# A change to a kernel

A Trainium2 kernel in raw Bass. Each change is traced through the code before it is run; then its result is given, and at the end why.

## The inputs

From the reference program:

~~~python
kernel_name = 'mk_gnn_resnorm_d2_gnn_r8_b892a2'
~~~

The reference program's inputs, by name, type and shape:

~~~text
x: float32 [12500, 32]
src: int32 [200000]
dst: int32 [200000]
edge_attr_3: float32 [200000, 3]
edge_attr_32: float32 [200000, 32]
edge_attr_4: float32 [200000, 4]
edge_weight: float32 [200000]
L0_gnn_W1: float32 [32, 64]
L0_gnn_b1: float32 [64]
L0_gnn_W2: float32 [64, 256]
L0_gnn_b2: float32 [256]
L0_gnn_si_w0: float32 [8, 8]
L0_gnn_si_w1: float32 [8, 8]
L1_gnn_w1: float32 [1, 64]
L1_gnn_b1: float32 [64]
L1_gnn_w2: float32 [64, 384]
L1_gnn_b2: float32 [384]
~~~

## The kernel

This version passes the check below. Parts that the changes do not touch are left out, as marked.

~~~python
from contextlib import ExitStack
from math import pi, sqrt
import numpy as np
import concourse.bass as bass
from concourse import mybir
F32, BF16, I32 = mybir.dt.float32, mybir.dt.bfloat16, mybir.dt.int32
ALU = mybir.AluOpType
ACT = mybir.ActivationFunctionType
AX_X = mybir.AxisListType.X
P = 128
N_NODES, N_EDGES = 12500, 200000
MUL, FEAT = 8, 32
HID = 64
TILES = 16
CHUNK = TILES * P
RING = 2
CHUNKS = -(-N_EDGES // (CHUNK * RING)) * RING
ROUNDS = CHUNKS // RING
EDGES = CHUNKS * CHUNK
SETS = 4
SET = CHUNK // SETS
GROUP_TILES = 4
GROUPS = TILES // GROUP_TILES
N_GROUPS = CHUNKS * GROUPS
GROUP = GROUP_TILES * P
BLOCKS = -(-N_NODES // P)
PASSES_ALL = BLOCKS
FAR = float(4 * BLOCKS * P)
SELF_CHUNKS = -(-BLOCKS // 4)
LN_EPS = 1e-5
MM = MUL * MUL
W_PATHS, PATHS = (4, 7), (6, 7)
HALF_TILES = (4, 2)
HALVES = tuple(TILES // h for h in HALF_TILES)
PLAN = TILES + 2 * GROUPS
PE_TILES = ((0, 8), (0, 9))
PE_HALVES = tuple(-(-PE_TILES[n][1] // HALF_TILES[n]) for n in range(2))
DVE_SUMS = (((8, 12), (12, 16)), ((9, 12), (12, 16)))
GEO = (4, 9)
FRAME_PARTS = 4
PART_TILES = CHUNKS * TILES // FRAME_PARTS
# ... lines 42 to 51 left out
class Steps:
    def __init__(self, eng, sem, base=0):
        self.eng, self.sem, self.base, self.n = eng, sem, base, 0
    def done(self, instruction):
        instruction.then_inc(self.sem, 1)
        self.n += 1
        return self.n
    def need(self, n):
        self.eng.wait_ge(self.sem, self.base + n)
BODY_STEPS, PROLOGUE_STEPS, TAIL_STEPS = (9, 10), (6, 7), (10, 12)
def build(nc, x, x_nodes, x_self, src, dst, dst_rows, sh, feat, rel, dist, identity, w1_0, b1_0, w2_0, si, w1_1, b1_1,
          w2_1, out):
    x1 = nc.dram_tensor("x1_rows", [BLOCKS * P, FEAT], F32).ap()
    frame_dram = nc.dram_tensor("frames", [P, CHUNKS * TILES * GEO[1]], F32).ap()
    off_dram = nc.dram_tensor("window_offsets", [N_GROUPS], I32).ap()
    rem_dram = nc.dram_tensor("window_remainders", [N_GROUPS], F32).ap()
    with ExitStack() as ctx:
        def sb(name, shape, dt=F32):
            return ctx.enter_context(nc.sbuf_tensor(name, shape, dt))
        def psum(name, shape, dt=F32):
            return ctx.enter_context(nc.psum_tensor(name, shape, dt))
        def sem(name):
            return ctx.enter_context(nc.semaphore(name))
        def slots(make):
            return [make(z) for z in range(RING)]
        table = sb("table", [P, BLOCKS + 1, FEAT])
        plan0 = sb("plan0", [P, CHUNKS, PLAN])
        plan = sb("plan", [P, CHUNKS, PLAN])
# ... lines 80 to 109 left out
        rem_f = sb("rem_f", [P, 4])
        src_sb = slots(lambda z: sb(f"src{z}", [P, TILES], I32))
        geo_sb = slots(lambda z: sb(f"geo{z}", [P, TILES * max(GEO)]))
        mlp_sb = slots(lambda z: sb(f"mlp{z}", [P, CHUNK]))
        rows = slots(lambda z: sb(f"rows{z}", [P, TILES, FEAT]))
        hidden = sb("hidden", [P, RING, CHUNK])
        plan_sb = slots(lambda z: sb(f"slot_plan{z}", [P, PLAN]))
        gap = sb("gap", [P, TILES, P], BF16)
        onehot = slots(lambda z: sb(f"onehot{z}", [P, TILES, P], BF16))
        last_part = slots(lambda z: sb(f"last_part{z}", [P, TILES, FEAT], BF16))
        q_sb = slots(lambda z: sb(f"q{z}", [P, TILES * PATHS[1] * MUL]))
        split = slots(lambda z: sb(f"split{z}", [P, GROUPS, 2 * FEAT]))
        msg = slots(lambda z: sb(f"msg{z}", [P, TILES, FEAT]))
        rest = slots(lambda z: sb(f"rest{z}", [P, TILES, FEAT]))
        prod = sb("prod", [P, TILES * PATHS[1] * MM])
        sums = sb("sums", [P, TILES * PATHS[1] * MUL])
        t_a = sb("t_a", [P, TILES * 9 * MUL])
        t_b = sb("t_b", [P, TILES * 9 * MUL])
# ... lines 128 to 130 left out
        acc = slots(lambda z: psum(f"acc{z}", [P, 512]))
# ... lines 132 to 157 left out
        class LayerSemaphores:
            def __init__(self, n):
                self.per_chunk = []
                def ring(name, count=1):
                    made = slots(lambda z: sem(f"l{n}_{name}{z}"))
                    self.per_chunk += [(semaphore, count) for semaphore in made]
                    return made
                self.src_loaded = ring("src_loaded", 16)
# ... lines 166 to 178 left out
                self.sums_copied = ring("sums_copied")
                self.messages_ready = ring("messages_ready")
                self.rest_ready = ring("rest_ready")
                self.parts_ready = ring("parts_ready")
                self.onehot_ready = ring("onehot_ready")
                self.scattered = ring("scattered")
                self.windows_split = ring("windows_split")
                self.dve_body = sem(f"l{n}_dve_body")
                self.dve_prologue = sem(f"l{n}_dve_prologue")
                self.dve_tail = sem(f"l{n}_dve_tail")
                self.act_steps = sem(f"l{n}_act_steps")
        layers = [LayerSemaphores(0), LayerSemaphores(1)]
        def upper(ap):
            return ap.bitcast(BF16)[:, :, 1::2]
        def products(n):
            if n == 0:
                return prod[:, 0:TILES * 6 * MM].rearrange("p (i h t c) -> p i h t c", i=MUL, h=2, t=TILES)
            return prod[:].rearrange("p (i h t c) -> p i h t c", i=MUL, h=1, t=TILES)
        def sums_by_half(n):
            h = 2 - n
            return sums[:, 0:TILES * PATHS[n] * MUL].rearrange("p (h t c) -> p h t c", h=h, t=TILES)
        block = ctx.enter_context(nc.Block())
        def passes(eng):
            eng.wait_ge(windows_known, 1)
            return eng.value_load(passes_i[0:1, 0:1], min_val=1, max_val=PASSES_ALL)
        def round_of(eng, j, i):
            return eng.snap(j * ROUNDS + (i + 1))
        def next_chunk(z, r):
            return 1 - z, r + z
        @block.sync
        def _(sp):
# ... lines 210 to 221 left out
            for s in layers:
                for semaphore, count in s.per_chunk:
                    sp.sem_inc(semaphore, count)
            sp.dma_start(rel_sb[:], rel).then_inc(loaded["rel"], 16)
            def stream(n, count):
# ... lines 227 to 257 left out
        def _(pool):
            nc.gpsimd.iota(iota[:], pattern=[[1, P]], base=0, channel_multiplier=0,
                           allow_small_or_imprecise_dtypes=True)
            nc.gpsimd.iota(iota_p[:], pattern=[[0, 1]], base=0, channel_multiplier=1,
                           allow_small_or_imprecise_dtypes=True).then_inc(iota_ready, 1)
            pool.wait_ge(iota_ready, 1)
            nc.gpsimd.memset(hidden[HID:P, :, :], 0.0).then_inc(hidden_filled, 1)
# ... lines 265 to 270 left out
            def gather(n, z, r):
                s = layers[n]
                pool.wait_ge(s.rows_read[z], r)
                pool.wait_ge(s.rows_copied[z], r)
                pool.wait_ge(s.src_loaded[z], r * 16 + 16)
                pool.sem_inc(gather_turns, 1)
                table_rows = x if n == 0 else x1
                for t in range(TILES):
                    nc.gpsimd.indirect_dma_start(
                        out=rows[z][:, t, :], out_offset=None, in_=table_rows,
                        in_offset=bass.IndirectOffsetOnAxis(ap=src_sb[z][:, t:t + 1], axis=0),
                    ).then_inc(s.rows_gathered[z], 16)
            def reset_counts(n, r):
                s = layers[n]
                for z in range(RING):
                    pool.wait_ge(s.rows_read[z], r + 1)
                    pool.wait_ge(s.rows_copied[z], r + 1)
                pool.sem_inc(gather_turns, 1)
                pool.inc_swdge_sem(s.rows_gathered, [ROUNDS * 16 * TILES] * RING, mode="sub")
                pool.sem_inc(s.counts_reset, 1)
            def gather_all(n, count):
                with pool.Fori(0, count) as j:
                    with pool.Fori(0, ROUNDS) as i:
                        r = round_of(pool, j, i)
                        for z in range(RING):
                            gather(n, z, r)
                    reset_counts(n, round_of(pool, j, ROUNDS - 1))
# ... lines 298 to 304 left out
        def _(act):
            def spread_windows():
                act.wait_ge(windows_known, 1)
                act.dma_start(rem_dram.rearrange("(r c) -> r c", c=4), rem_f[0:N_GROUPS // 4, :]
                             ).then_inc(windows_stored, 16)
                act.dma_start(off_dram.rearrange("(r c) -> r c", c=4), off_i[0:N_GROUPS // 4, :]
                             ).then_inc(windows_stored, 16)
                act.wait_ge(windows_stored, 32)
                act.dma_start(rem_sb[:], rem_dram.unsqueeze(0).broadcast_to([P, N_GROUPS])).then_inc(loaded["rem"], 16)
                act.dma_start(offs0[:, GROUPS:], off_dram.unsqueeze(0)).then_inc(loaded["offs"], 16)
            def store_frames():
                act.wait_ge(lengths_squared, 1)
                lengths = work[:, 0:CHUNKS * TILES]
                nc.scalar.activation(lengths, lengths, ACT.Sqrt).then_inc(lengths_ready, 1)
                for part in range(FRAME_PARTS):
                    cols = PART_TILES * GEO[1]
                    act.wait_ge(frames_ready, part + 1)
                    act.dma_start(frame_dram[:, part * cols:(part + 1) * cols],
                                  prod[:, part % 2 * cols:part % 2 * cols + cols]).then_inc(frames_stored[part % 2], 16)
            def hide(n, z, r, half):
                s = layers[n]
                c0 = half * 2 * SET
                if half == 0:
                    act.wait_ge(s.weights_ready[z], r * HALVES[n])
                if n == 0:
                    act.wait_ge(s.hidden_summed[z], r * 2 + half + 1)
                    nc.scalar.activation(hidden[0:HID, z, c0:c0 + SET], hps[0:HID, :], ACT.Relu,
                                         bias=b1_sb[0:HID, 0:1])
                    nc.scalar.activation(hidden[0:HID, z, c0 + SET:c0 + 2 * SET], hps[HID:P, :], ACT.Relu,
                                         bias=b1_sb[HID:P, 0:1]).then_inc(s.hidden_ready[z], 1)
                else:
                    if half == 0:
                        act.wait_ge(s.mlp_loaded[z], r * 16 + 16)
                    nc.scalar.activation(hidden[0:HID, z, c0:c0 + 2 * SET], mlp_sb[z][0:HID, c0:c0 + 2 * SET],
                                         ACT.Relu, bias=b1_sb[0:HID, 1:2], scale=w1c_sb[:, 0:1]
                                         ).then_inc(s.hidden_ready[z], 1)
            def load_geo(n, k, z, r):
                s = layers[n]
                act.wait_ge(s.geo_used[z], r)
                if n == 0:
                    act.dma_start(geo_sb[z][:, 0:TILES * GEO[0]], sh[bass.ds(k, 1)].rearrange("k p c -> p (k c)")
                                  ).then_inc(s.geo_loaded[z], 16)
                else:
                    act.dma_start(geo_sb[z][:], frame_dram[:, bass.ds(k * (TILES * GEO[1]), TILES * GEO[1])]
                                  ).then_inc(s.geo_loaded[z], 16)
            def copy_rows(n, i, z, r):
                s = layers[n]
                act.wait_ge(s.weights_used[z], r * HALVES[n])
                act.wait_ge(s.rows_gathered[z], i * (16 * TILES) + 16 * TILES)
                s_ = rows[z][:, :, 0:MUL]
                if n == 0:
                    qa = q_sb[z][:, 0:TILES * 3 * MUL].rearrange("p (t a i) -> p t a i", t=TILES, a=3)
                    nc.scalar.activation(qa[:, :, 2, :], s_, ACT.Copy).then_inc(s.rows_copied[z], 1)
                else:
                    q = q_sb[z][:].rearrange("p (t a i) -> p t a i", t=TILES, i=MUL)
                    nc.scalar.activation(q[:, :, 0, :], s_, ACT.Copy)
                    nc.scalar.activation(q[:, :, 2, :], s_, ACT.Copy).then_inc(s.rows_copied[z], 1)
            def complete_q(z, r):
                s = layers[1]
                q = q_sb[z][:].rearrange("p (t a i) -> p t a i", t=TILES, i=MUL)
                act.wait_ge(s.rows_read[z], r + 1)
                nc.scalar.activation(q[:, :, 1, :], q[:, :, 3, :], ACT.Copy).then_inc(s.q_completed[z], 1)
            def copy_plan(n, k, z, r, steps):
                act.wait_ge(layers[n].windows_split[z], r)
                steps.done(nc.scalar.activation(plan_sb[z][:], plan[:, bass.ds(k, 1), :].rearrange("p k c -> p (k c)"),
                                                ACT.Copy))
            def distances(n, z, r, half, steps):
                s = layers[n]
                if half == 0:
                    steps.need(steps.n)
                    act.wait_ge(s.onehot_ready[1 - z], r + z)
                for t in range(half * TILES // 2, (half + 1) * TILES // 2):
                    ins = nc.scalar.activation(gap[:, t, :], iota[:], ACT.Abs, bias=plan_sb[z][:, t:t + 1])
                steps.done(ins)
            def one_hots(n, z, steps):
                s = layers[n]
                for half in range(2):
                    steps.need(steps.n - 1 + half)
                    t0, t1 = half * TILES // 2, (half + 1) * TILES // 2
                    ins = nc.scalar.activation(onehot[z][:, t0:t1, :], gap[:, t0:t1, :], ACT.Relu, scale=-1.0, bias=1.0)
                ins.then_inc(s.onehot_ready[z], 1)
            def copy_sums(n, z, r):
                s = layers[n]
                a, b = PE_TILES[n]
                cols = (b - a) * PATHS[n] * MUL
                act.wait_ge(s.products_summed[z], r + 1)
                nc.scalar.activation(sums_by_half(n)[:, :, a:b, :],
                                     red[:, 0:cols].rearrange("p (h t c) -> p h t c", h=2 - n, t=b - a), ACT.Copy
                                     ).then_inc(s.sums_copied[z], 1)
            def split_windows(n, z, r):
                s = layers[n]
                act.wait_ge(s.scattered[z], r + 1)
                for g in range(GROUPS):
                    for w in range(2):
                        ins = nc.scalar.activation(split[z][:, g, w * FEAT:(w + 1) * FEAT],
                                                   acc[z][:, g * FEAT:(g + 1) * FEAT], ACT.Identity,
                                                   scale=plan_sb[z][:, TILES + g * 2 + w:TILES + g * 2 + w + 1])
                ins.then_inc(s.windows_split[z], 1)
            def loop(n, count):
                s = layers[n]
                def body(i, z, r, last, steps):
                    k = i * RING + z
                    z1, r1 = next_chunk(z, r)
                    tail = last and z == RING - 1
                    if not tail:
                        copy_plan(n, k + 1, z1, r1, steps)
                        if n == 0:
                            copy_rows(n, i + z, z1, r1)
                        distances(n, z1, r1, 0, steps)
                    if not last:
                        load_geo(n, k + RING, z, r + 1)
                    if not tail:
                        distances(n, z1, r1, 1, steps)
                        if n == 0:
                            one_hots(n, z1, steps)
                    if not last:
                        hide(n, z, r + 1, 0)
                        if n == 1:
                            hide(n, z, r + 1, 1)
                    if n == 1:
                        if not tail:
                            one_hots(n, z1, steps)
                        if not last:
                            copy_rows(n, i + 1, z, r + 1)
                    if n == 0:
                        split_windows(n, z, r)
                        if not last:
                            hide(n, z, r + 1, 1)
                    if n == 1 and not last:
                        complete_q(z, r + 1)
                    if not tail:
                        copy_sums(n, z1, r1)
                    if n == 1:
                        split_windows(n, z, r)
                with act.Fori(0, count) as j:
                    r0 = round_of(act, j, 0)
                    steps = Steps(act, s.act_steps, (r0 - 1) * (RING * 3))
                    act.wait_ge(s.counts_reset, j + 1)
                    for z in range(RING):
                        load_geo(n, z, z, r0)
                    for z in range(RING):
                        for half in range(2):
                            hide(n, z, r0, half)
                    act.wait_ge(windows_moved, (0 if n == 0 else count + 1) + j + 1)
                    copy_plan(n, 0, 0, r0, steps)
                    copy_rows(n, 0, 0, r0)
                    if n == 1:
                        complete_q(0, r0)
                    for half in range(2):
                        distances(n, 0, r0, half, steps)
                    one_hots(n, 0, steps)
                    if n == 1:
                        copy_rows(n, 0, 1, r0)
                    copy_sums(n, 0, r0)
                    if n == 1:
                        complete_q(1, r0)
                    with act.Fori(0, ROUNDS - 1) as i:
# ... lines 462 to 469 left out
            def deviations(n):
                act.wait_ge(var_ready, n + 1)
                nc.scalar.activation(node_b[:], node_a[:], ACT.Sqrt, scale=1.0 / FEAT, bias=eps[:, 0:1]
                                     ).then_inc(std_ready, 1)
# ... lines 474 to 487 left out
        def _(pe):
            pe.wait_ge(loaded["self"], 32)
            for r in range(-(-SELF_CHUNKS // 4)):
                if r >= 4:
                    pe.wait_ge(self_added, r - 3)
                for c in range(4 * r, min(4 * r + 4, SELF_CHUNKS)):
                    col = (r % 4) * 512 + (c % 4) * P
                    ins = nc.tensor.matmul(wps[:, col:col + P], xs[:, c, :], si_sb[:], start=True, stop=True)
                ins.then_inc(self_ready, 1)
            def sum_hidden(n, z, r, half):
                s = layers[n]
                if half == 0:
                    pe.wait_ge(s.mlp_loaded[z], r * 16 + 16)
                    pe.wait_ge(s.hidden_ready[1 - z], (r + z) * 2)
                else:
                    pe.wait_ge(s.hidden_ready[z], r * 2 + 1)
                nc.tensor.matmul(hps[:], w1_sb[:, half, :], mlp_sb[z][:, 0:SET], start=True, stop=True
                                 ).then_inc(s.hidden_summed[z], 1)
            def weigh(n, z, r, halves, first=False):
                s = layers[n]
                H, T = HALVES[n], HALF_TILES[n]
                w2 = w2_sb[n][:].rearrange("p a c -> p (a c)")
                for q in halves:
                    if q == 0 or q == H // 2:
                        pe.wait_ge(s.hidden_ready[z], r * 2 + (1 if q == 0 else 2))
                    if q >= 2:
                        pe.wait_ge(s.weights_used[z], r * H + (q - 1))
                    elif first:
                        pe.wait_ge(s.weights_used[1 - z], r * H)
                    else:
                        pe.wait_ge(s.weights_used[1 - z], (r + z) * H + (q - 1))
                    for t in range(T):
                        col = (q % 2) * 1024 + t * (1024 // T)
                        e0 = (q * T + t) * P
                        ins = nc.tensor.matmul(wps[:, col:col + W_PATHS[n] * MM], hidden[:, z, e0:e0 + P], w2,
                                               start=True, stop=True)
                    ins.then_inc(s.weights_ready[z], 1)
            def sum_products(n, z, r):
                s = layers[n]
                a, b = PE_TILES[n]
                cols = (b - a) * PATHS[n] * MUL
                pr = products(n)
                pe.wait_ge(s.weights_used[z], r * HALVES[n] + PE_HALVES[n])
                pe.wait_ge(s.sums_copied[1 - z], r + z)
                for i in range(MUL):
                    ins = nc.tensor.matmul(red[:, 0:cols], ident[:], pr[:, i, :, a:b, :], start=(i == 0),
                                           stop=(i == MUL - 1))
                ins.then_inc(s.products_summed[z], 1)
            def scatter(n, z, r):
                s = layers[n]
                pe.wait_ge(s.onehot_ready[z], r + 1)
                pe.wait_ge(s.parts_ready[z], r + 1)
                pe.wait_ge(s.windows_split[z], r)
                cut = (upper(msg[z][:]), upper(rest[z][:]), last_part[z][:])
                for t in range(TILES):
                    g, tg = divmod(t, GROUP_TILES)
                    for part in range(3):
                        ins = nc.tensor.matmul(acc[z][:, g * FEAT:(g + 1) * FEAT], onehot[z][:, t, :],
                                               cut[part][:, t, :], start=(tg == 0 and part == 0),
                                               stop=(tg == GROUP_TILES - 1 and part == 2))
                ins.then_inc(s.scattered[z], 1)
            def loop(n, count):
                H = HALVES[n]
                def body(z, r, last):
                    z1, r1 = next_chunk(z, r)
                    if last and z == RING - 1:
                        scatter(n, z, r)
                        return
                    if n == 0:
                        weigh(n, z1, r1, range(2, H))
                        if not last:
                            sum_hidden(n, z, r + 1, 0)
                        scatter(n, z, r)
                        if not last:
                            sum_hidden(n, z, r + 1, 1)
                        sum_products(n, z1, r1)
                        if not last:
                            weigh(n, z, r + 1, (0, 1))
                    else:
                        weigh(n, z1, r1, range(2, H - 2))
                        sum_products(n, z1, r1)
                        weigh(n, z1, r1, range(H - 2, H))
                        if not last:
                            weigh(n, z, r + 1, (0, 1))
                        scatter(n, z, r)
                with pe.Fori(0, count) as j:
                    r0 = round_of(pe, j, 0)
                    if n == 0:
                        for half in range(2):
                            sum_hidden(n, 0, r0, half)
                    weigh(n, 0, r0, (0, 1), True)
                    if n == 0:
                        for half in range(2):
                            sum_hidden(n, 1, r0, half)
                    weigh(n, 0, r0, range(2, H))
                    sum_products(n, 0, r0)
                    weigh(n, 1, r0, (0, 1))
                    with pe.Fori(0, ROUNDS - 1) as i:
                        r = round_of(pe, j, i)
                        for z in range(RING):
                            body(z, r, False)
                    r = round_of(pe, j, ROUNDS - 1)
                    for z in range(RING):
                        body(z, r, True)
            pe.wait_ge(loaded["weights"], 64)
            pe.wait_ge(consts_ready, 1)
            pe.wait_ge(w2_scaled, 1)
            pe.wait_ge(hidden_filled, 2)
            count = passes(pe)
            loop(0, count)
            loop(1, count)
        @block.vector
        def _(dve):
            st = Steps(dve, setup_steps)
            def chain(instruction):
                st.need(st.done(instruction))
            ROWS = N_GROUPS // 4
# ... lines 605 to 662 left out
            def by_chunk(ap):
                return ap.rearrange("p (k t) -> p k t", t=TILES)
# ... lines 665 to 720 left out
            def vec_im(ap):
                return ap.rearrange("p t (i m) -> p t i m", m=3)
            def vec_mi(ap):
                return ap.rearrange("p t (i m) -> p t m i", m=3)
            def q_a(z):
                return q_sb[z][:, 0:TILES * 3 * MUL].rearrange("p (t a i) -> p t a i", t=TILES, a=3)
            def q_b(z):
                return q_sb[z][:, TILES * 3 * MUL:TILES * 6 * MUL].rearrange("p (t m i) -> p t m i", t=TILES, m=3)
            def q_all(z):
                return q_sb[z][:].rearrange("p (t a i) -> p t a i", t=TILES, i=MUL)
            def harmonics(z):
                return geo_sb[z][:, 0:TILES * GEO[0]].rearrange("p (t c) -> p t c", c=GEO[0])
            def frames(z):
                return geo_sb[z][:].rearrange("p (t f m) -> p t f m", t=TILES, m=3)
            def sums_of(n, half=0):
                return sums_by_half(n)[:, half].rearrange("p t (a o) -> p t a o", o=MUL)
            def multiply(n, z, r, q):
                s = layers[n]
                T = HALF_TILES[n]
                t0 = q * T
                C = PATHS[n] * MM
                w = wps[:, (q % 2) * 1024:(q % 2) * 1024 + 1024].rearrange("p (t c) -> p t c", t=T)
                pr = products(n)
                dve.wait_ge(s.weights_ready[z], r * HALVES[n] + q + 1)
                if n == 0:
                    nc.vector.tensor_tensor(
                        pr[:, :, 1, t0:t0 + T, :].rearrange("p i t (m o) -> p t m i o", m=3),
                        w[:, :, 3 * MM:4 * MM].rearrange("p t (i o) -> p t i o", o=MUL).unsqueeze(2)
                        .broadcast_to([P, T, 3, MUL, MUL]),
                        q_b(z)[:, t0:t0 + T].unsqueeze(4).broadcast_to([P, T, 3, MUL, MUL]), ALU.mult)
                    if q == 0:
                        dve.wait_ge(s.rows_copied[z], r + 1)
                    ins = nc.vector.tensor_tensor(
                        pr[:, :, 0, t0:t0 + T, :].rearrange("p i t (a o) -> p t a i o", a=3),
                        w[:, :, 0:3 * MM].rearrange("p t (a i o) -> p t a i o", a=3, o=MUL),
                        q_a(z)[:, t0:t0 + T].unsqueeze(4).broadcast_to([P, T, 3, MUL, MUL]), ALU.mult)
                else:
                    if q == 0:
                        dve.wait_ge(s.q_completed[z], r + 1)
                    ins = nc.vector.tensor_tensor(
                        pr[:, :, 0, t0:t0 + T, :].rearrange("p i t (a o) -> p t a i o", a=7),
                        w[:, :, 0:C].rearrange("p t (a i o) -> p t a i o", a=7, o=MUL),
                        q_all(z)[:, t0:t0 + T].unsqueeze(4).broadcast_to([P, T, 7, MUL, MUL]), ALU.mult)
                ins.then_inc(s.weights_used[z], 1)
            def sum_tiles(n, z, r, which, st):
                s = layers[n]
                t0, t1 = DVE_SUMS[n][which]
                dve.wait_ge(s.weights_used[z], r * HALVES[n] + -(-t1 // HALF_TILES[n]))
                st.done(nc.vector.tensor_reduce(
                    sums_by_half(n)[:, :, t0:t1, :], products(n)[:, :, :, t0:t1, :].rearrange("p i h t c -> p h t c i"),
                    AX_X, ALU.add))
            def cut_message(n, z, r):
                s = layers[n]
                dve.wait_ge(s.messages_ready[z], r + 1)
                nc.vector.tensor_tensor(rest[z][:], msg[z][:], upper(msg[z][:]), ALU.subtract).then_inc(s.rest_ready[z], 1)
            def cut_rest(n, z, r):
                s = layers[n]
                dve.wait_ge(s.rest_ready[z], r + 1)
                nc.vector.tensor_tensor(last_part[z][:], rest[z][:], upper(rest[z][:]), ALU.subtract
                                        ).then_inc(s.parts_ready[z], 1)
            def project(n, i, z, r, st):
                s = layers[n]
                dve.wait_ge(s.geo_loaded[z], r * 16 + 16)
                dve.wait_ge(s.rows_gathered[z], i * (16 * TILES) + 16 * TILES)
                v_ = rows[z][:, :, MUL:FEAT]
                if n == 0:
                    ins = nc.vector.tensor_tensor(
                        vec_im(t_a[:, 0:TILES * 3 * MUL].rearrange("p (t c) -> p t c", t=TILES)), vec_im(v_),
                        harmonics(z)[:, :, 1:4].unsqueeze(2).broadcast_to([P, TILES, MUL, 3]), ALU.mult)
                else:
                    ins = nc.vector.tensor_tensor(
                        t_a[:].rearrange("p (t f i m) -> p t f i m", t=TILES, f=3, m=3),
                        vec_im(v_).unsqueeze(2).broadcast_to([P, TILES, 3, MUL, 3]),
                        frames(z).unsqueeze(3).broadcast_to([P, TILES, 3, MUL, 3]), ALU.mult)
                return st.done(ins)
            def project_sum(n, z):
                s = layers[n]
                if n == 0:
                    ins = nc.vector.tensor_reduce(
                        q_a(z)[:, :, 1, :], t_a[:, 0:TILES * 3 * MUL].rearrange("p (t i m) -> p t i m", t=TILES, m=3),
                        AX_X, ALU.add)
                else:
                    ins = nc.vector.tensor_reduce(
                        q_sb[z][:].rearrange("p (t c) -> p t c", t=TILES)[:, :, 3 * MUL:6 * MUL],
                        t_a[:].rearrange("p (t c m) -> p t c m", t=TILES, m=3), AX_X, ALU.add)
                ins.then_inc(s.rows_read[z], 1)
            def scale_rows(z, st):
                sh0 = harmonics(z)[:, :, 0:1]
                st.done(nc.vector.tensor_tensor(q_a(z)[:, :, 0, :], rows[z][:, :, 0:MUL],
                                                sh0.broadcast_to([P, TILES, MUL]), ALU.mult))
                return st.done(nc.vector.tensor_tensor(q_b(z), vec_mi(rows[z][:, :, MUL:FEAT]),
                                                       sh0.unsqueeze(3).broadcast_to([P, TILES, 3, MUL]), ALU.mult))
            def differ(z, r, st):
                dve.wait_ge(layers[1].rows_read[z], r + 1)
                q = q_all(z)
                return st.done(nc.vector.tensor_tensor(q[:, :, 6, :], q[:, :, 4, :], q[:, :, 5, :], ALU.subtract))
            def add_window(g, cols, z, st):
                if g:
                    st.need(add_window.last)
                window = flat[:, bass.ds(cols[g], 2 * FEAT)]
                add_window.last = st.done(nc.vector.tensor_tensor(window, window, split[z][:, g, :], ALU.add))
            def load_columns(k):
                _, cols = nc.values_load_multi_w_load_instructions(
                    offs[0:1, bass.ds(k * GROUPS, GROUPS)], engines=(mybir.EngineType.DVE,), min_val=0,
                    max_val=(BLOCKS - 1) * FEAT)
                return cols
            def body0(i, z, r, st, tail):
                s = layers[0]
                k = i * RING + z
                z1, r1 = next_chunk(z, r)
                sm, sm_v = sums_of(0, 0), sums_of(0, 1)
                cols = load_columns(k)
                if not tail:
                    projected = project(0, i + z, z1, r1, st)
                st.need(0)
                dve.wait_ge(s.windows_split[z1], r + z)
                add_window(0, cols, z1, st)
                add_window(1, cols, z1, st)
                if not tail:
                    scaled = scale_rows(z1, st)
                add_window(2, cols, z1, st)
                if not tail:
                    st.need(projected)
                    project_sum(0, z1)
                along = t_b[:, 0:TILES * 3 * MUL].rearrange("p (t o m) -> p t o m", t=TILES, m=3)
                dve.wait_ge(s.sums_copied[z], r + 1)
                nc.vector.tensor_tensor(
                    along, sm[:, :, 2, :].unsqueeze(3).broadcast_to([P, TILES, MUL, 3]),
                    harmonics(z)[:, :, 1:4].unsqueeze(2).broadcast_to([P, TILES, MUL, 3]), ALU.mult
                ).then_inc(s.geo_used[z], 1)
                nc.vector.tensor_tensor(msg[z][:, :, 0:MUL], sm[:, :, 0, :], sm[:, :, 1, :], ALU.add)
                add_window(3, cols, z1, st)
                dve.wait_ge(s.geo_used[z], r + 1)
                nc.vector.tensor_tensor(
                    vec_im(msg[z][:, :, MUL:FEAT]), along, sm_v.rearrange("p t m o -> p t o m"), ALU.add
                ).then_inc(s.messages_ready[z], 1)
                if not tail:
                    st.need(scaled)
# ... lines 859 to 869 left out
            def prologue0(r, st):
                projected = project(0, 0, 0, r, st)
                scaled = scale_rows(0, st)
                st.need(projected)
                project_sum(0, 0)
                st.need(scaled)
                dve.wait_ge(layers[0].rows_read[0], r + 1)
                for q in range(HALVES[0]):
                    multiply(0, 0, r, q)
                for which in range(len(DVE_SUMS[0])):
                    sum_tiles(0, 0, r, which, st)
            def body1(i, z, r, st, last, tail):
# ... lines 882 to 915 left out
                    multiply(1, z1, r1, 5)
                cut_message(1, z, r)
                if not last:
                    projected = project(1, i + 1, z, r + 1, st)
                cut_rest(1, z, r)
                cols = load_columns(k)
                dve.wait_ge(s.windows_split[z1], r + z)
                add_window(0, cols, z1, st)
                if not last:
                    st.need(projected)
                    project_sum(1, z)
                add_window(1, cols, z1, st)
                if not tail:
                    sum_tiles(1, z1, r1, 0, st)
                add_window(2, cols, z1, st)
                if not tail:
                    multiply(1, z1, r1, 6)
                add_window(3, cols, z1, st)
                if not tail:
                    multiply(1, z1, r1, 7)
                if not last:
                    differ(z, r + 1, st)
                if not tail:
                    sum_tiles(1, z1, r1, 1, st)
            def prologue1(r, st):
                for z in range(RING):
                    st.need(project(1, 0, z, r, st))
                    project_sum(1, z)
                    st.need(differ(z, r, st))
                for q in range(HALVES[1]):
                    multiply(1, 0, r, q)
                for which in range(len(DVE_SUMS[1])):
                    sum_tiles(1, 0, r, which, st)
            def body(n, i, z, r, st, last, tail):
                if n == 0:
                    body0(i, z, r, st, tail)
                else:
                    body1(i, z, r, st, last, tail)
            def loop(n, count):
                s = layers[n]
                with dve.Fori(0, count) as j:
                    r0 = round_of(dve, j, 0)
                    st = Steps(dve, s.dve_prologue, j * PROLOGUE_STEPS[n])
                    dve.wait_ge(s.counts_reset, j + 1)
                    st.need(st.done(nc.vector.memset(split[1][:], 0.0)))
                    (prologue0, prologue1)[n](r0, st)
                    assert st.n == PROLOGUE_STEPS[n], ("prologue", n, st.n)
                    st.need(st.n)
                    dve.sem_inc(dve_turns, 1)
                    bodies = CHUNKS - 1
                    with dve.Fori(0, ROUNDS - 1) as i:
                        r = round_of(dve, j, i)
                        for z in range(RING):
                            st = Steps(dve, s.dve_body, j * (bodies * BODY_STEPS[n])
                                       + i * (RING * BODY_STEPS[n]) + (z + 1) * BODY_STEPS[n])
                            body(n, i, z, r, st, False, False)
                            assert st.n == BODY_STEPS[n], ("body", n, st.n)
                    r = round_of(dve, j, ROUNDS - 1)
                    st = Steps(dve, s.dve_body, j * (bodies * BODY_STEPS[n]) + bodies * BODY_STEPS[n])
                    body(n, ROUNDS - 1, 0, r, st, True, False)
                    for _ in range(st.n, BODY_STEPS[n]):
                        st.done(dve.nop())
                    st.need(st.n)
                    dve.sem_inc(dve_turns, 1)
                    st = Steps(dve, s.dve_tail, j * TAIL_STEPS[n])
                    body(n, ROUNDS - 1, 1, r, st, True, True)
                    cols = load_columns(CHUNKS)
                    dve.wait_ge(s.windows_split[1], r + 1)
                    st.need(st.n)
                    for g in range(GROUPS):
                        add_window(g, cols, 1, st)
                    st.need(st.n)
                    dve.wait_ge(s.onehot_ready[1], r + 1)
                    st.done(nc.vector.tensor_scalar(offs[:], offs[:], FEAT, None, ALU.add))
                    st.done(nc.vector.tensor_scalar(plan[:, :, 0:TILES], plan[:, :, 0:TILES], float(P), None, ALU.add))
                    assert st.n == TAIL_STEPS[n], ("tail", n, st.n)
                    st.need(st.n)
                    dve.nop().then_inc(windows_moved, 1)
            def first_windows():
                st.done(nc.vector.tensor_copy(offs[:], offs0[:]))
                chain(nc.vector.tensor_copy(plan[:], plan0[:]))
                dve.nop().then_inc(windows_moved, 1)
            def normalize(n):
# ... lines 999 to 1004 left out
                chain(nc.vector.tensor_tensor(sq_, nodes, nodes, ALU.mult))
                nc.vector.tensor_reduce(node_a[:], sq_, AX_X, ALU.add).then_inc(var_ready, 1)
                dve.wait_ge(std_ready, n + 1)
                chain(nc.vector.reciprocal(node_c[:], node_b[:]))
# ... lines 1009 to 1021 left out
_OUT = ((N_NODES, FEAT), "float32")
def kernel(x, src, dst, edge_attr_3, edge_attr_32, edge_attr_4, edge_weight, L0_gnn_W1, L0_gnn_b1, L0_gnn_W2,
# ... lines 1024 to 1026 left out
    def padded(a, n, value):
        a = np.asarray(a)
        return np.concatenate([a, np.full((n - a.shape[0], *a.shape[1:]), value, a.dtype)])
    def by_partition(a):
        return np.swapaxes(a.reshape(CHUNKS, TILES, P, *a.shape[1:]), 1, 2)
    def all_by_partition(a):
        return np.swapaxes(by_partition(a), 0, 1).reshape(P, CHUNKS * TILES, *a.shape[1:])
# ... lines 1034 to 1041 left out
    S = np.zeros((4, FEAT, 4, FEAT), np.float32)
# ... lines 1043 to 1046 left out
    def with_bias(w, b, paths):
        cols = np.concatenate([c.ravel() for c in paths])
        out = np.zeros((P, len(cols)), np.float32)
        out[:HID] = np.asarray(w)[:, cols]
        out[HID] = np.asarray(b)[cols]
        return out.reshape(P, len(paths), MM)
# ... lines 1053 to 1078 left out
    args, ins = {}, {}
    for name, a in arrays.items():
        ins[f"in_{name}"] = np.ascontiguousarray(a)
        args[name] = nc.dram_tensor(f"in_{name}", a.shape, mybir.dt.from_np(a.dtype), kind="ExternalInput").ap()
    out = nc.dram_tensor("out_0", _OUT[0], F32, kind="ExternalOutput").ap()
# ... lines 1084 to 1087 left out
~~~

## The check

Each version is built for the chip and then run in the instruction-level simulator with its race detector on. The run must end, and the outputs must be finite and agree with the reference within bounds. A version can fail by a data race, a semaphore race, a deadlock, NaN or inf, wrong values, a read of memory that it has not written, or a refusal by the build. The simulator fills memory that was never written with NaN and refuses most reads of bytes that still belong to an earlier tile.

## Change 1, to the kernel above

~~~diff
--- before.py
+++ after.py
@@ -58,7 +58,7 @@
         return self.n
     def need(self, n):
         self.eng.wait_ge(self.sem, self.base + n)
-BODY_STEPS, PROLOGUE_STEPS, TAIL_STEPS = (9, 10), (6, 7), (10, 12)
+BODY_STEPS, PROLOGUE_STEPS, TAIL_STEPS = (9, 10), (7, 8), (10, 12)
 def build(nc, x, x_nodes, x_self, src, dst, dst_rows, sh, feat, rel, dist, identity, w1_0, b1_0, w2_0, si, w1_1, b1_1,
           w2_1, out):
     x1 = nc.dram_tensor("x1_rows", [BLOCKS * P, FEAT], F32).ap()
@@ -113,12 +113,12 @@
         mlp_sb = slots(lambda z: sb(f"mlp{z}", [P, CHUNK]))
         rows = slots(lambda z: sb(f"rows{z}", [P, TILES, FEAT]))
         hidden = sb("hidden", [P, RING, CHUNK])
-        plan_sb = slots(lambda z: sb(f"slot_plan{z}", [P, PLAN]))
+        plan_sb = slots(lambda z: sb(f"slot_plan{z}", [P, TILES]))
+        mask_sb = slots(lambda z: sb(f"slot_masks{z}", [P, 2 * GROUPS]))
         gap = sb("gap", [P, TILES, P], BF16)
         onehot = slots(lambda z: sb(f"onehot{z}", [P, TILES, P], BF16))
         last_part = slots(lambda z: sb(f"last_part{z}", [P, TILES, FEAT], BF16))
         q_sb = slots(lambda z: sb(f"q{z}", [P, TILES * PATHS[1] * MUL]))
-        split = slots(lambda z: sb(f"split{z}", [P, GROUPS, 2 * FEAT]))
         msg = slots(lambda z: sb(f"msg{z}", [P, TILES, FEAT]))
         rest = slots(lambda z: sb(f"rest{z}", [P, TILES, FEAT]))
         prod = sb("prod", [P, TILES * PATHS[1] * MM])
@@ -182,7 +182,9 @@
                 self.parts_ready = ring("parts_ready")
                 self.onehot_ready = ring("onehot_ready")
                 self.scattered = ring("scattered")
-                self.windows_split = ring("windows_split")
+                self.windows_added = slots(lambda z: sem(f"l{n}_windows_added{z}"))
+                self.per_chunk.append((self.windows_added[0], 1))
+                self.masks_copied = ring("masks_copied")
                 self.dve_body = sem(f"l{n}_dve_body")
                 self.dve_prologue = sem(f"l{n}_dve_prologue")
                 self.dve_tail = sem(f"l{n}_dve_tail")
@@ -365,9 +367,13 @@
                 act.wait_ge(s.rows_read[z], r + 1)
                 nc.scalar.activation(q[:, :, 1, :], q[:, :, 3, :], ACT.Copy).then_inc(s.q_completed[z], 1)
             def copy_plan(n, k, z, r, steps):
-                act.wait_ge(layers[n].windows_split[z], r)
-                steps.done(nc.scalar.activation(plan_sb[z][:], plan[:, bass.ds(k, 1), :].rearrange("p k c -> p (k c)"),
-                                                ACT.Copy))
+                act.wait_ge(layers[n].onehot_ready[z], r)
+                steps.done(nc.scalar.activation(plan_sb[z][:], plan[:, bass.ds(k, 1), 0:TILES].rearrange(
+                    "p k c -> p (k c)"), ACT.Copy))
+            def copy_masks(n, k, z, r):
+                act.wait_ge(layers[n].windows_added[z], r)
+                nc.scalar.activation(mask_sb[z][:], plan[:, bass.ds(k, 1), TILES:PLAN].rearrange("p k c -> p (k c)"),
+                                     ACT.Copy).then_inc(layers[n].masks_copied[z], 1)
             def distances(n, z, r, half, steps):
                 s = layers[n]
                 if half == 0:
@@ -376,8 +382,9 @@
                 for t in range(half * TILES // 2, (half + 1) * TILES // 2):
                     ins = nc.scalar.activation(gap[:, t, :], iota[:], ACT.Abs, bias=plan_sb[z][:, t:t + 1])
                 steps.done(ins)
-            def one_hots(n, z, steps):
-                s = layers[n]
+            def one_hots(n, z, r, steps):
+                s = layers[n]
+                act.wait_ge(s.scattered[z], r)
                 for half in range(2):
                     steps.need(steps.n - 1 + half)
                     t0, t1 = half * TILES // 2, (half + 1) * TILES // 2
@@ -391,15 +398,6 @@
                 nc.scalar.activation(sums_by_half(n)[:, :, a:b, :],
                                      red[:, 0:cols].rearrange("p (h t c) -> p h t c", h=2 - n, t=b - a), ACT.Copy
                                      ).then_inc(s.sums_copied[z], 1)
-            def split_windows(n, z, r):
-                s = layers[n]
-                act.wait_ge(s.scattered[z], r + 1)
-                for g in range(GROUPS):
-                    for w in range(2):
-                        ins = nc.scalar.activation(split[z][:, g, w * FEAT:(w + 1) * FEAT],
-                                                   acc[z][:, g * FEAT:(g + 1) * FEAT], ACT.Identity,
-                                                   scale=plan_sb[z][:, TILES + g * 2 + w:TILES + g * 2 + w + 1])
-                ins.then_inc(s.windows_split[z], 1)
             def loop(n, count):
                 s = layers[n]
                 def body(i, z, r, last, steps):
@@ -416,26 +414,23 @@
                     if not tail:
                         distances(n, z1, r1, 1, steps)
                         if n == 0:
-                            one_hots(n, z1, steps)
+                            one_hots(n, z1, r1, steps)
                     if not last:
                         hide(n, z, r + 1, 0)
                         if n == 1:
                             hide(n, z, r + 1, 1)
                     if n == 1:
                         if not tail:
-                            one_hots(n, z1, steps)
+                            one_hots(n, z1, r1, steps)
                         if not last:
                             copy_rows(n, i + 1, z, r + 1)
-                    if n == 0:
-                        split_windows(n, z, r)
-                        if not last:
-                            hide(n, z, r + 1, 1)
+                    if n == 0 and not last:
+                        hide(n, z, r + 1, 1)
                     if n == 1 and not last:
                         complete_q(z, r + 1)
                     if not tail:
                         copy_sums(n, z1, r1)
-                    if n == 1:
-                        split_windows(n, z, r)
+                    copy_masks(n, k, z, r)
                 with act.Fori(0, count) as j:
                     r0 = round_of(act, j, 0)
                     steps = Steps(act, s.act_steps, (r0 - 1) * (RING * 3))
@@ -452,7 +447,7 @@
                         complete_q(0, r0)
                     for half in range(2):
                         distances(n, 0, r0, half, steps)
-                    one_hots(n, 0, steps)
+                    one_hots(n, 0, r0, steps)
                     if n == 1:
                         copy_rows(n, 0, 1, r0)
                     copy_sums(n, 0, r0)
@@ -537,7 +532,7 @@
                 s = layers[n]
                 pe.wait_ge(s.onehot_ready[z], r + 1)
                 pe.wait_ge(s.parts_ready[z], r + 1)
-                pe.wait_ge(s.windows_split[z], r)
+                pe.wait_ge(s.windows_added[z], r)
                 cut = (upper(msg[z][:]), upper(rest[z][:]), last_part[z][:])
                 for t in range(TILES):
                     g, tg = divmod(t, GROUP_TILES)
@@ -814,11 +809,23 @@
                 dve.wait_ge(layers[1].rows_read[z], r + 1)
                 q = q_all(z)
                 return st.done(nc.vector.tensor_tensor(q[:, :, 6, :], q[:, :, 4, :], q[:, :, 5, :], ALU.subtract))
-            def add_window(g, cols, z, st):
+            def add_window(n, g, cols, z, r, st, final=False):
+                s = layers[n]
                 if g:
                     st.need(add_window.last)
+                else:
+                    dve.wait_ge(s.scattered[z], r)
+                    dve.wait_ge(s.masks_copied[z], r)
                 window = flat[:, bass.ds(cols[g], 2 * FEAT)]
-                add_window.last = st.done(nc.vector.tensor_tensor(window, window, split[z][:, g, :], ALU.add))
+                for w in range(2):
+                    part = window[:, w * FEAT:(w + 1) * FEAT]
+                    ins = nc.vector.scalar_tensor_tensor(
+                        out=part, in0=acc[z][:, g * FEAT:(g + 1) * FEAT],
+                        scalar=mask_sb[z][:, g * 2 + w:g * 2 + w + 1], in1=part, op0=ALU.mult, op1=ALU.add)
+                add_window.last = st.done(ins)
+                if g == GROUPS - 1 and not final:
+                    st.need(add_window.last)
+                    dve.sem_inc(s.windows_added[z], 1)
             def load_columns(k):
                 _, cols = nc.values_load_multi_w_load_instructions(
                     offs[0:1, bass.ds(k * GROUPS, GROUPS)], engines=(mybir.EngineType.DVE,), min_val=0,
@@ -833,12 +840,11 @@
                 if not tail:
                     projected = project(0, i + z, z1, r1, st)
                 st.need(0)
-                dve.wait_ge(s.windows_split[z1], r + z)
-                add_window(0, cols, z1, st)
-                add_window(1, cols, z1, st)
+                add_window(0, 0, cols, z1, r + z, st)
+                add_window(0, 1, cols, z1, r + z, st)
                 if not tail:
                     scaled = scale_rows(z1, st)
-                add_window(2, cols, z1, st)
+                add_window(0, 2, cols, z1, r + z, st)
                 if not tail:
                     st.need(projected)
                     project_sum(0, z1)
@@ -849,7 +855,7 @@
                     harmonics(z)[:, :, 1:4].unsqueeze(2).broadcast_to([P, TILES, MUL, 3]), ALU.mult
                 ).then_inc(s.geo_used[z], 1)
                 nc.vector.tensor_tensor(msg[z][:, :, 0:MUL], sm[:, :, 0, :], sm[:, :, 1, :], ALU.add)
-                add_window(3, cols, z1, st)
+                add_window(0, 3, cols, z1, r + z, st)
                 dve.wait_ge(s.geo_used[z], r + 1)
                 nc.vector.tensor_tensor(
                     vec_im(msg[z][:, :, MUL:FEAT]), along, sm_v.rearrange("p t m o -> p t o m"), ALU.add
@@ -919,18 +925,17 @@
                     projected = project(1, i + 1, z, r + 1, st)
                 cut_rest(1, z, r)
                 cols = load_columns(k)
-                dve.wait_ge(s.windows_split[z1], r + z)
-                add_window(0, cols, z1, st)
+                add_window(1, 0, cols, z1, r + z, st)
                 if not last:
                     st.need(projected)
                     project_sum(1, z)
-                add_window(1, cols, z1, st)
+                add_window(1, 1, cols, z1, r + z, st)
                 if not tail:
                     sum_tiles(1, z1, r1, 0, st)
-                add_window(2, cols, z1, st)
+                add_window(1, 2, cols, z1, r + z, st)
                 if not tail:
                     multiply(1, z1, r1, 6)
-                add_window(3, cols, z1, st)
+                add_window(1, 3, cols, z1, r + z, st)
                 if not tail:
                     multiply(1, z1, r1, 7)
                 if not last:
@@ -957,7 +962,8 @@
                     r0 = round_of(dve, j, 0)
                     st = Steps(dve, s.dve_prologue, j * PROLOGUE_STEPS[n])
                     dve.wait_ge(s.counts_reset, j + 1)
-                    st.need(st.done(nc.vector.memset(split[1][:], 0.0)))
+                    st.done(nc.vector.memset(mask_sb[1][:], 0.0))
+                    st.need(st.done(nc.vector.memset(acc[1][:, 0:GROUPS * FEAT], 0.0)))
                     (prologue0, prologue1)[n](r0, st)
                     assert st.n == PROLOGUE_STEPS[n], ("prologue", n, st.n)
                     st.need(st.n)
@@ -980,10 +986,9 @@
                     st = Steps(dve, s.dve_tail, j * TAIL_STEPS[n])
                     body(n, ROUNDS - 1, 1, r, st, True, True)
                     cols = load_columns(CHUNKS)
-                    dve.wait_ge(s.windows_split[1], r + 1)
                     st.need(st.n)
                     for g in range(GROUPS):
-                        add_window(g, cols, 1, st)
+                        add_window(n, g, cols, 1, r + 1, st, True)
                     st.need(st.n)
                     dve.wait_ge(s.onehot_ready[1], r + 1)
                     st.done(nc.vector.tensor_scalar(offs[:], offs[:], FEAT, None, ALU.add))
~~~

### Trace

1. The diff, in order.
- `PROLOGUE_STEPS` goes from (6, 7) to (7, 8).
- `plan_sb` shrinks to `[P, TILES]`; a new ring `mask_sb` `[P, 8]` appears; `split` is removed.
- Semaphores: `windows_split` is removed. `windows_added` is added, with only slot 0 in `per_chunk`, and `masks_copied` is a full ring.
- `copy_plan` waits `onehot_ready[z] >= r`. `copy_masks` is new.
- `one_hots` gains `scattered[z] >= r`.
- `split_windows` and its calls go; `copy_masks(n, k, z, r)` ends each ACT body.
- `scatter` waits `windows_added[z] >= r`.
- `add_window` reads PSUM `acc[z]` with a mask scalar, waits `scattered` and `masks_copied`, and increments `windows_added` unless final.
- `loop` on DVE memsets `mask_sb[1]` and `acc[1][:, 0:128]`.

2. Step counts. Layer 0 prologue: two memsets, `project`, two in `scale_rows`, two `sum_tiles`: 7. Layer 1: two memsets, two times (`project` + `differ`), two `sum_tiles`: 8. Both match, and the base `j * PROLOGUE_STEPS[n]` follows. `add_window` still calls `st.done` once per group, so body and tail counts stand. ACT still has one `copy_plan` and two `distances` per chunk, the 3 in `RING * 3`; `copy_masks` takes no step.

3. Semaphore values of `windows_added`. `round_of` starts at 1, and `sp.sem_inc` preloads each per-chunk semaphore with its count, here 1.
- Slot 0: `scatter(0, 1)` and `copy_masks(0, 1)` need 1, the preload. DVE body z=1, r=1 adds slot 0 with `r + z` = 2 and raises it to 2, which round 2 needs.
- Slot 1 starts at 0. DVE body z=0, r=1 adds slot 1 with r=1: `scattered[1] >= 1` and `masks_copied[1] >= 1` are preloads. This is the dummy add; it raises slot 1 to 1, which `scatter(n, 1, 1)` and `copy_masks(…, 1, 1)` need.
- Middle round r: the dummy's place is taken by the add of chunk (1, r-1), raising slot 1 to r.
- Last: the final add of slot 1 has `final=True` and does not count, so slot 1 stays at ROUNDS. In the next pass the dummy add raises it to ROUNDS+1, exactly what `scatter(1, ROUNDS+1)` wants. Slot 0 ends at ROUNDS+1, right for the next pass. No drift.

4. Is the dummy add fed defined bytes? `acc[1]` columns 0 to 127 and `mask_sb[1]` are zeroed, with `st.need(st.done(...))` on the second memset; ScalarE and VectorE queues are strict FIFO according to the Trainium skill's PSUM page, and `st.need(st.n)` precedes the bodies. The add reads `acc[1][:, g*32:(g+1)*32]`, g up to 3, so 128 columns cover it. Zero times zero plus window leaves the window. A memset in a later pass follows the final add, behind `st.need(st.n)`; PE and ACT cannot touch slot 1 until the dummy's increment.

5. Operand legality. `scalar_tensor_tensor` has `in0` in PSUM, `in1` and the scalar in SBUF, output SBUF, all from partition 0. The Trainium skill's PSUM page allows a VectorE instruction one tensor input from PSUM; here there is one. Memset writes fp32 to PSUM, a 4-byte dtype. The two halves `w` write disjoint 32-column parts, and `add_window.last` comes from the second, with the next group waiting on it since windows may overlap.

6. `mask_sb` hazards. `copy_masks(z, r)` overwrites after `windows_added[z] >= r`. That increment stands behind `st.need(add_window.last)` for the preceding add, so the readers are finished. The reader waits `masks_copied[z] >= r` with r one above the chunk's round: slot 0 uses r+1, slot 1 uses r for chunk r-1, the tail r+1. All name the right copy. The mask columns `TILES:PLAN` of `plan` are never altered by the tail's `plan[:, :, 0:TILES]` update, and the final add's mask wait orders the last copy before it.

7. `plan_sb` now reused after `onehot_ready[z] >= r`. Its readers are `distances`, whose completion `one_hots` awaits through `steps.need`. Closed. `onehot[z]` is read by `scatter`; formerly `copy_plan`'s wait covered it, now `act.wait_ge(s.scattered[z], r)` does. Across layers the layer 1 semaphore is preloaded, so does anything order layer 0's last scatter? The raise of `windows_moved` that layer 1 waits for is made by DVE only after the final adds waited `scattered`, and ACT waits for it before `copy_plan`.

8. Other protection lost with the removed waits.
- `msg[z]`, `rest`, `last_part`: DVE body (z, r) rewrites them; the preceding DVE body waited `scattered[z]` for the earlier chunk.
- `sums`: layer 0 `split_windows` stood before `copy_sums(z1)`. Now `copy_sums` waits `products_summed[z1]`, and on PE `scatter(z, r)` precedes `sum_products(z1, r1)`; the scatter waits `parts_ready[z]`, which follows the reads of `sums`. The Trainium skill's TensorE page says matmuls start and complete in program order. Closed. In layer 1 the split already came after `copy_sums`.
- `acc[z]`: PE rewrites after `windows_added[z] >= r`. Each `acc` is `[P, 512]` fp32, a whole bank, so DVE on one slot and PE on the other do not meet in a bank.

9. Deadlock? DVE body (1, r) needs `masks_copied[0] >= r+1`, from the end of ACT body (0, r). That body needs `copy_sums(1, r)`, fed by multiplies of DVE body (0, r), and in layer 0 `hide(0, r+1, 1)`, fed by PE after `scatter(0, r)`, fed by DVE body (0, r). All precede DVE body (1, r). Layer 0 lines 859 to 869, partly unseen, hold that body's remaining work.
 Layer 1: DVE body (0, r) puts multiplies 6 and 7 after its first add, which needs `scattered[1] >= r` from PE body (1, r-1) and masks from ACT body (1, r-1). That ACT body's `copy_sums(0, r)` needs 5 halves, multiplied before the adds (q up to 5 printed); `complete_q(1, r)` needs `project_sum(1, 1)` of DVE body (1, r-1), which waits only on masks from ACT body (0, r-1). The new `one_hots` wait asks for the same slot's previous scatter, one PE body back. Acyclic.

10. Semaphore races. A wait on `windows_added[z] >= r` in ACT or PE passes before the next increment, since that add needs `masks_copied` and `scattered` from those very engines. `scattered[1] >= r` on DVE: the next scatter needs the increment that follows. `masks_copied` likewise. The preload by SP and the DVE increment of slot 0 are chained through `scattered[0] >= 2`.

11. Weighing. No fault followed from the printed lines. The riskiest new access is DVE reading `acc[z]` and `mask_sb[z]`; the rewriting is closed by `pe.wait_ge(s.windows_added[z], r)` and the same wait in `copy_masks`, with the uncounted final add balanced by the dummy. Residual doubt lies in the unseen lines of `loop`, `body0` and `body1`. The forecast is a pass.

Verdict before the run: it passes the check (chance of passing: 85 in 100).

### Result

The version passed the check. It also gave the right result on a Trainium2 chip.

## Why change 1 passed

A near version failed with a data race:

~~~text
RaceCondition: Single-core race (core 0)
WRITE(slot_masks1) without proper synchronization with prior op READ(slot_masks1) which is DVE instruction #5409, but this WRITE is only synchronized with DVE instructions through #5404.
Prior Instruction I-3784 : DVE TensorScalarPtr out=[dt.float32@table_set:R[DVE_tmp_3782][[3168, 128], [1, 32]]] in=[dt.float32@acc1_set:[[512, 128], [1, 32]], dt.float32@slot_masks1_set:[[8, 128], [1, 1]], dt.float32@table_set:R[DVE_tmp_3782][[3168, 128], [1, 32]]] op0=AluOpType.mult reverse0=False op1=AluOpType.add reverse1=False apply_transpose=False is_tensor_scalar_addr=False is_scalar_tensor_tensor=True is_tensor_tensor_scan=False negate_second_output=False 
[cut]
~~~

From that version to this one:

~~~diff
--- before.py
+++ after.py
@@ -183,5 +183,6 @@
                 self.onehot_ready = ring("onehot_ready")
                 self.scattered = ring("scattered")
-                self.windows_added = ring("windows_added")
+                self.windows_added = slots(lambda z: sem(f"l{n}_windows_added{z}"))
+                self.per_chunk.append((self.windows_added[0], 1))
                 self.masks_copied = ring("masks_copied")
                 self.dve_body = sem(f"l{n}_dve_body")
@@ -809,5 +810,5 @@
                 q = q_all(z)
                 return st.done(nc.vector.tensor_tensor(q[:, :, 6, :], q[:, :, 4, :], q[:, :, 5, :], ALU.subtract))
-            def add_window(n, g, cols, z, r, st):
+            def add_window(n, g, cols, z, r, st, final=False):
                 s = layers[n]
                 if g:
@@ -823,5 +824,5 @@
                         scalar=mask_sb[z][:, g * 2 + w:g * 2 + w + 1], in1=part, op0=ALU.mult, op1=ALU.add)
                 add_window.last = st.done(ins)
-                if g == GROUPS - 1:
+                if g == GROUPS - 1 and not final:
                     st.need(add_window.last)
                     dve.sem_inc(s.windows_added[z], 1)
@@ -988,5 +989,5 @@
                     st.need(st.n)
                     for g in range(GROUPS):
-                        add_window(n, g, cols, 1, r + 1, st)
+                        add_window(n, g, cols, 1, r + 1, st, True)
                     st.need(st.n)
                     dve.wait_ge(s.onehot_ready[1], r + 1)
~~~

The risky place is slot 1's mask buffer. Each pass begins with a dummy add: DVE body z=0 reads the zeroed `mask_sb[1]` and `acc[1]` before any slot 1 chunk has been scattered. ACT's `copy_masks(n, k, 1, r)` must not overwrite `mask_sb[1]` until the add before it has finished reading.

Its guard is `act.wait_ge(layers[n].windows_added[z], r)`. In the near version `ring("windows_added")` preloads slot 1 with 1, so the wait for 1 is met before the dummy add counts. Slot 1 then stays one ahead through the first pass, and the counted final add puts it one further ahead in each later pass. The message fits this: a write of `slot_masks1` ordered with DVE only through #5404, while read #5409, a `TensorScalarPtr` on `acc1` and `slot_masks1`, is not covered. That it is an `add_window` read follows from the operands; which round's is not named.

Here only `windows_added[0]` is in `per_chunk`, so slot 1 starts at 0 and reaches 1 only after `st.need(add_window.last)` and `dve.sem_inc(s.windows_added[z], 1)`. `final=True` keeps the final add uncounted: the dummy and ROUNDS-1 adds give ROUNDS per pass, so the next pass cannot start one ahead. The rule comes from the code's own counts; the message confirms the buffer and the read that the write is not ordered after.

The trace in hindsight. The forecast was right. Step 3 decided it, with step 6: slot 1 starts at 0, the dummy makes it 1, and the uncounted final add leaves ROUNDS, so each mask copy waits for the add before it.

Step 9 is false in "which waits only on masks from ACT body (0, r-1)": before `project_sum(1, z)` that DVE body also waits `scattered[0] >= r`, and `project` waits `geo_loaded` and `rows_gathered`. The cycle argument survives, as those come from earlier work.

Steps 8 and 9 lean on left-out lines of `body0` and `body1`; the passing run settles that doubt for the check, and the stated chip run gave the right result.

To carry over. When a dummy first access joins a ring semaphore that is preloaded, count preload, dummy and final increments for each slot across two passes, and check that the wait guarding the overwrite cannot be met before the read it protects.
